# A change to a kernel

A Trainium2 kernel in raw Bass. Each change is traced through the code before it is run; then its result is given, and at the end why.

## The inputs

From the reference program:

~~~python
kernel_name = 'mk_flamingo_gated_d2_seqx_r8_9b3e4b'
~~~

The reference program's inputs, by name, type and shape:

~~~text
x: float32 [16, 128, 256]
ctx_2048: float32 [16, 128, 256]
mask_BxS2_if1: int32 [16, 128]
g_xattn: float32 [2]
g_ffn: float32 [2]
L0_xattn_ln_w: float32 [256]
L0_xattn_ln_b: float32 [256]
L0_xattn_wq: float32 [2048, 256]
L0_xattn_wq_scale: float32 []
L0_xattn_q_in_scale: float32 [256]
L0_xattn_wqx: float32 [2048, 256]
L0_xattn_wqx_scale: float32 []
L0_xattn_qx_in_scale: float32 [256]
L0_xattn_wk: float32 [1024, 256]
L0_xattn_wk_scale: float32 []
L0_xattn_k_in_scale: float32 [256]
L0_xattn_wv: float32 [1024, 256]
L0_xattn_wv_scale: float32 []
L0_xattn_v_in_scale: float32 [256]
L0_xattn_w_kv_x: float32 [2048, 256]
L0_xattn_qln_w: float32 [128]
L0_xattn_qln_b: float32 [128]
L0_xattn_kln_w: float32 [128]
L0_xattn_kln_b: float32 [128]
L0_xattn_qxln_w: float32 [128]
L0_xattn_qxln_b: float32 [128]
L0_xattn_kxln_w: float32 [128]
L0_xattn_kxln_b: float32 [128]
L0_xattn_wproj: float32 [256, 4096]
L0_xattn_proj_w_scale: float32 []
L0_xattn_proj_in_scale: float32 []
L0_xattn_proj_smooth: float32 [4096]
L0_ffn_gate_w: float32 [704, 256]
L0_ffn_up_w: float32 [704, 256]
L0_ffn_down_w: float32 [256, 704]
L0_ffn_gate_s: float32 [704]
L0_ffn_up_s: float32 [704]
L0_ffn_down_s: float32 [256]
L1_xattn_w_q: float32 [256, 256]
L1_xattn_w_k: float32 [64, 256]
L1_xattn_w_v: float32 [64, 256]
L1_xattn_w_o: float32 [256, 256]
L1_xattn_b_o: float32 [256]
L1_ffn_w_gate: float32 [256, 8]
L1_ffn_w1: float32 [8, 256, 1024]
L1_ffn_w2: float32 [8, 1024, 256]
~~~

## The kernel

This version passes the check below. Parts that the changes do not touch are left out, as marked.

~~~python
from contextlib import ExitStack
import numpy as np
import concourse.bass as bass
from concourse import mybir
F32 = mybir.dt.float32
FR = mybir.dt.float32r
BF16 = mybir.dt.bfloat16
I32 = mybir.dt.int32
U32 = mybir.dt.uint32
U16 = mybir.dt.uint16
ALU = mybir.AluOpType
ACT = mybir.ActivationFunctionType
AX = mybir.AxisListType.X
NB = 16
S = 128
H = 256
NT = NB * S
EPS = 1e-5
G = 8
N = G * NB
# ... lines 21 to 25 left out
NI = 6
E = 8
CAP = 256
# ... lines 29 to 32 left out
SC1 = float(1 / np.sqrt(8.0))
# ... lines 34 to 37 left out
    at, n = {}, 0
    for name in SMALL:
        at[name] = n
# ... lines 41 to 44 left out
        self.sem, self.n = sem, 0
    def up(self):
        self.n += 1
        return self.sem, 1
    def at(self):
        return self.sem, self.n
def build(nc, x, xctxT, maskT, maskrow, small, wqT, wqxT, wkT, wvT, wkvT, smooth, wprojT, gateT, upT, downT, downs,
          w1q, w1k, w1v, w1o, bo, wgate, w1, w2, out):
    AT, NSMALL = small_columns()
    ctx = ExitStack()
    with ctx:
        def sem(name):
            return ctx.enter_context(nc.semaphore("s_" + name))
# ... lines 58 to 60 left out
            def sb(name, shape, dt=F32):
                return stack.enter_context(nc.sbuf_tensor(name, shape, dt))
# ... lines 63 to 65 left out
        PA = psum("PA", [128, 1024])
        B1 = psum("B1", [128, 512])
        B2 = psum("B2", [128, 512])
        SS = psum("SS", [128, 512])
        PO = psum("PO", [128, 2, 512])
        PC = psum("PC", [128, 512])
        PT = PC[:, 256:512].bitcast(BF16)
        POa, POb = PO[:, 0, :], PO[:, 1, :]
        PAh = [PA[:, 0:512], PA[:, 512:1024]]
        sb = sbt(ctx)
        X = sb("X", [128, NB, H])
        sm = sb("sm", [128, NSMALL])
        identf = sb("identf", [128, 128])
        identb = sb("identb", [128, 128], BF16)
        negib = sb("negib", [128, 128], BF16)
# ... lines 81 to 83 left out
        XF = ZX[:, 0]
# ... lines 85 to 87 left out
        th = sb("th", [128, 4])
# ... lines 89 to 97 left out
        acs, vs, ps = Steps(s_act), Steps(s_dve), Steps(s_pool)
# ... lines 99 to 163 left out
        sb = sbt(att0)
# ... lines 165 to 174 left out
        sb = sbt(early)
# ... lines 176 to 178 left out
        sb = sbt(att0)
        PH1 = sb("PH1", [128, 4, H], FR)
# ... lines 181 to 209 left out
        half = sb("half", [128, 12])
# ... lines 211 to 223 left out
        s_S, s_mx, s_ST, s_ex, s_LO, s_y0, s_ys, s_rb, s_T2, s_rt, s_C, s_add = (
            sem(n) for n in ("S", "mx", "ST", "ex", "LO", "y0", "ys", "rb", "T2", "rt", "C", "add"))
# ... lines 226 to 775 left out
        def pool_weights_proj(p, g):
            p.wait_ge(s_ph, g + 1)
            p.tensor_tensor(PLo[g % 2][:].rearrange("p c n -> p (c n)"), WR[:], PH[g % 2][:].rearrange("p c n -> p (c n)"),
                            ALU.subtract).then_inc(s_pl, 1)
        def pool_rstd(p, i):
            j, h = divmod(i, 2)
            if h:
                v_ = vv[j % 2][:]
                p.wait_ge(s_red, 2 * j + 2)
                p.tensor_scalar(v_, v_, 1.0 / 128, EPS, ALU.mult, ALU.add).then_inc(*ps.up())
                p.wait_ge(*ps.at())
                p.tensor_tensor(yy[j % 2][:], v_, half[:], ALU.pow).then_inc(s_rstd, 1)
        def pool_rounded(p, i):
            p.wait_ge(s_ys, i + 1)
            p.tensor_tensor(RB[i % 2][:], YS[:], M[:], ALU.subtract).then_inc(s_rb, 1)
        def pool_attention_0(p):
            p.memset(identf[:], 0.0).then_inc(*ps.up())
# ... lines 793 to 795 left out
            p.memset(half[:], -0.5).then_inc(*ps.up())
# ... lines 797 to 838 left out
        sb = sbt(ctx)
# ... lines 840 to 846 left out
        zrow = nc.dram_tensor("zrow", [NT, H], F32, kind="Internal").ap()
        eout = nc.dram_tensor("eout", [2 * NT, H], F32, kind="Internal").ap()
# ... lines 849 to 855 stand in the diff
        qsc = nc.dram_tensor("qsc", [3, H, NT], BF16, kind="Internal").ap()
        ksc = nc.dram_tensor("ksc", [3, 64, NT], BF16, kind="Internal").ap()
        QPART = (0, 0, 1, 0, 2, 1)
        KPART = (0, 1, 0, 2, 0, 1)
        NP = len(QPART)
        ffn0 = ExitStack()
        sb = sbt(ffn0)
        DS = sb("DS", [128, H])
# ... lines 864 to 867 left out
        XL = sb("XL", [128, 2, NT], FR)
        GH = sb("GH", [128, 2, 2, INTER], FR)
        GL = sb("GL", [128, 2, 2, INTER], FR)
        DW = sb("DW", [128, NI, H])
        T16 = sb("T16", [128, 4096])
        WQ = sb("WQ", [128, 2, H])
        QS2 = [T16[:, 1536 * i:1536 * i + 1536].bitcast(BF16).rearrange("p (t z n) -> p t z n", t=2, z=3) for i in range(2)]
        RQ = [T16[:, 3072 + 512 * i:3584 + 512 * i] for i in range(2)]
        WK = sb("WK", [128, 2, 64])
# ... lines 877 to 883 stand in the diff
        mrow = HD[1][:].rearrange("p n t -> p (n t)")[:, 0:NT].bitcast(I32)
        mrf = mrow.bitcast(F32)
        bank = {0: (SS, POa), 1: (POb, PC)}
        s_f, s_gh, s_gl0, s_gl1, s_fd, s_dw = (sem(n) for n in ("f", "gh", "gl0", "gl1", "fd", "dw"))
        s_xh, s_xld, s_xlp = (sem(n) for n in ("xh", "xld", "xlp"))
# ... lines 889 to 896 stand in the diff
        def layer_root_count(layer, q4):
            return 3 * (layer - 1) + q4 + 1
        def layer_norm_count(layer, q4):
            return 4 * (layer - 1) + q4 + 1
        def after_attention_0(e):
            e.wait_ge(s_add, N)
            e.wait_ge(s_xf, 6)
        def sp_feed_forward_0(sp):
# ... lines 905 to 910 left out
            sp.dma_start(DS[:], downs.broadcast_to([128, H])).then_inc(s_fd, 16)
# ... lines 912 to 916 left out
            sp.dma_start(mrow, maskrow.broadcast_to([128, NT])).then_inc(s_row, 16)
            sp.dma_start(mcol[:], maskT).then_inc(s_row, 16)
            sp.dma_start(BO[:], bo.broadcast_to([128, H])).then_inc(s_row, 16)
            for q4 in range(4):
                if q4 < 2:
                    sp.wait_ge(s_kv, q4 + 1)
                    sp.dma_start(CT[q4], xc[:, :, 512 * q4 + 1024:512 * q4 + 1536]).then_inc(s_ct[q4 + 2], 16)
                sp.wait_ge(s_kl, q4 + 1)
                if q4:
# ... lines 926 to 932 stand in the diff
        def pe_gate_up(pe, q4, n):
            i = NI * q4 + n
            m = 128 if n < 5 else 64
            q = slice(512 * q4, 512 * q4 + 512)
# ... lines 937 to 949 left out
        def pe_down(pe, q4):
            for j in range(4):
                b = 4 * q4 + j
                ps_ = (B1, B2)[b % 2]
# ... lines 954 to 956 left out
                if j == 0:
                    pe.wait_ge(s_hd, NI * q4 + NI)
                if b >= 2:
                    pe.wait_ge(s_fx, b - 1)
                for n in range(NI):
                    m = 128 if n < 5 else 64
                    t = pe.matmul(ps_[:, 0:H], HD[q4 % 2][0:m, n, 128 * j:128 * j + 128], DW[0:m, n, :], start=n == 0,
                                  stop=n == NI - 1)
                t.then_inc(s_down, 1)
        def pe_keys_values(pe, q4):
            ct = CT[q4 % 2]
            if q4 == 0:
                pe.wait_ge(s_wkv, 32)
# ... lines 970 to 976 stand in the diff
            for j in range(4):
                for c in range(2):
                    t = pe.matmul(PAh[1][:, 64 * j:64 * j + 64], ct[:, c, 128 * j:128 * j + 128], WV[:, c, :], start=c == 0,
                                  stop=c == 1)
            t.then_inc(s_kv, 1)
        def pe_last_turn(pe):
            pe.wait_ge(s_lnorm, layer_norm_count(1, 3))
            for c, ps_ in ((0, B1), (1, B2)):
                for j in range(4):
                    t = pe.transpose(ps_[:, 128 * j:128 * j + 128], z_of(12 + j)[:, 128 * c:128 * c + 128], identf[:])
                t.then_inc(s_tz, 1)
        def pe_query_turn(pe, q4):
# ... lines 989 to 995 stand in the diff
                pe.wait_ge(s_qr, 2 * q4)
            for c, ps_ in enumerate((B1[:], B2[:]) if q4 == 3 else PAh):
                for j in range(4):
                    t = pe.transpose(ps_[:, 128 * j:128 * j + 128], z_of(4 * q4 + j)[:, 128 * c:128 * c + 128], identf[:])
# ... lines 1000 to 1031 left out
        def act_parts(a, q4):
            q = slice(512 * q4, 512 * q4 + 512)
            a.wait_ge(s_xf, 2 * q4 + 2)
            a.activation(XH[:, :, q], XF[:, :, q], ACT.Copy).then_inc(s_xh, 1)
        def act_silu(a, q4, n):
# ... lines 1037 to 1041 left out
            a.activation(SG[i % 2][0:m, :], bank[i % 2][0][0:m, :], ACT.Silu,
                         scale=sm[0:m, AT["gate_s"] + n:AT["gate_s"] + n + 1]).then_inc(s_silu, 1)
        def act_keys_values(a, q4):
            ks = KS[q4 % 2]
            a.wait_ge(s_kk, q4 + 1)
            if q4 >= 2:
                a.wait_ge(s_ks, 16 * (q4 - 1))
            a.activation(ks[:, 0, :], PAh[0][0:64, :], ACT.Copy).then_inc(s_ka, 1)
# ... lines 1050 to 1059 stand in the diff
                a.activation(XF[:, c, 1536:2048], ps_[:], ACT.Copy).then_inc(s_xf, 1)
            act_parts(a, 3)
        def act_query_turn(a, q4):
            for c, ps_ in enumerate((B1[:], B2[:]) if q4 == 3 else PAh):
# ... lines 1064 to 1067 left out
                a.activation(XF[:, c, 512 * q4:512 * q4 + 512], ps_, ACT.Copy).then_inc(s_qxt, 1)
        def act_query_proj(a, q4):
            qs = QS2[q4 % 2]
            if q4 == 0:
                a.wait_ge(s_kv, 4)
                a.wait_ge(s_ks, 64)
            if q4 >= 2:
                a.wait_ge(s_qst[q4 - 2], 32)
            for ti, ps_ in enumerate((SS[:], POa) if q4 == 3 else PAh):
                a.wait_ge(s_qp, 2 * q4 + ti + 1)
                a.activation(qs[:, ti, 0, :], ps_, ACT.Copy).then_inc(s_qpa, 1)
                a.wait_ge(s_qr, 2 * q4 + ti + 1)
                a.activation(qs[:, ti, 1, :], RQ[ti], ACT.Copy).then_inc(s_qpa, 1)
        def act_feed_forward_0(a):
            after_attention_0(a)
            a.wait_ge(s_f, 32)
            for n in range(2):
                a.activation(GH[:, n], GR[:, n], ACT.Copy).then_inc(s_gh, 1)
# ... lines 1086 to 1101 left out
        def dve_parts(v, q4):
            q = slice(512 * q4, 512 * q4 + 512)
            v.wait_ge(s_xh, q4 + 1)
            v.tensor_tensor(XL[:, :, q], XF[:, :, q], XH[:, :, q], ALU.subtract).then_inc(s_xld, 1)
# ... lines 1106 to 1112 left out
            v.scalar_tensor_tensor(out=HD[q4 % 2][0:m, n, :], in0=bank[i % 2][1][0:m, :],
                                   scalar=sm[0:m, AT["up_s"] + n:AT["up_s"] + n + 1], in1=SG[i % 2][0:m, :], op0=ALU.mult,
                                   op1=ALU.mult).then_inc(s_hd, 1)
        def dve_keys_values(v, q4):
            ks = KS[q4 % 2]
            v.wait_ge(s_ka, 2 * q4 + 1)
# ... lines 1119 to 1129 stand in the diff
            v.wait_ge(*vs.at())
            v.tensor_scalar(mrf, mrf, 0.0, NEG, ALU.is_equal, ALU.mult).then_inc(*vs.up())
            v.wait_ge(*vs.at())
            v.wait_ge(s_caus, 1)
            v.tensor_tensor(MS[:], mrf.rearrange("p (b m) -> p b m", m=128),
                            caus[:].unsqueeze(1).broadcast_to([128, NB, 128]), ALU.add).then_inc(*vs.up())
            v.tensor_copy(mcf[:], mcol[:]).then_inc(*vs.up())
            v.wait_ge(*vs.at())
            v.tensor_scalar(mcf[:], mcf[:], 0.0, NEG, ALU.is_equal, ALU.mult)
            v.tensor_scalar(BO[:], BO[:], th[:, 1:2], None, ALU.mult).then_inc(s_mask, 1)
# ... lines 1140 to 1151 left out
        def dve_down(v, q4):
            for j in range(4):
                b = 4 * q4 + j
                v.wait_ge(s_down, b + 1)
                v.tensor_tensor(X[:, b, :], (B1, B2)[b % 2][:, 0:H], X[:, b, :], ALU.add).then_inc(s_fx, 1)
            v.wait_ge(s_fx, 4 * q4 + 4)
        def dve_query_proj(v, q4):
            qs = QS2[q4 % 2]
            for ti, ps_ in enumerate((SS[:], POa) if q4 == 3 else PAh):
                v.wait_ge(s_qpa, 4 * q4 + 2 * ti + 1)
                v.tensor_tensor(RQ[ti], ps_, qs[:, ti, 0, :], ALU.subtract).then_inc(s_qr, 1)
                v.wait_ge(s_qpa, 4 * q4 + 2 * ti + 2)
                v.tensor_tensor(qs[:, ti, 2, :], RQ[ti], qs[:, ti, 1, :], ALU.subtract).then_inc(s_ql, 1)
        def dve_feed_forward_0(v):
            after_attention_0(v)
            v.wait_ge(s_gh, 1)
            v.tensor_tensor(GL[:, 0], GR[:, 0], GH[:, 0], ALU.subtract).then_inc(s_gl0, 1)
# ... lines 1169 to 1171 left out
            v.tensor_scalar(DS[:], DS[:], th[:, 2:3], None, ALU.mult).then_inc(*vs.up())
# ... lines 1173 to 1202 left out
                            QS2[q4 % 2][:, ti]).then_inc(s_qst[q4], 16)
        def pool_parts(p, q4):
# ... lines 1205 to 1214 stand in the diff
        def pool_feed_forward_0(p):
            after_attention_0(p)
# ... lines 1217 to 1230 stand in the diff
            pool_query_stores(p, 0)
            pool_layer_root(p, 2, 2)
# ... lines 1233 to 1235 left out
        att1 = ExitStack()
        sb = sbt(att1)
# ... lines 1238 to 1266 stand in the diff
        def heads_at(i):
            b, d = divmod(i, 4)
            return b, 2 * d, slice(128 * b, 128 * b + 128)
        def after_feed_forward_0(e):
            e.wait_ge(s_ql, 8)
        def sp_next_rows(sp, k):
# ... lines 1273 to 1278 stand in the diff
            sp.dma_start(WG[:], wgate.rearrange("(c p) n -> p c n", p=128)).then_inc(s_wog, 16)
            sp.wait_ge(s_mask, 1)
            for q4 in range(4):
                sp.wait_ge(s_qst[q4], 32)
                for half in range(2):
                    for z in range(NP):
                        r0 = 64 * half + 8 * z
                        src = qsc[QPART[z]].rearrange("(a h d) t -> h d a t", h=2, d=8)[half]
# ... lines 1287 to 1292 stand in the diff
                                 trif.unsqueeze(1).broadcast_to([128, NT * H // 128 // 128, 128])).then_inc(s_z, 16)
                if n - 2 in NEXT:
                    sp_next_rows(sp, NEXT[n - 2])
        def pe_raw(pe, i):
# ... lines 1297 to 1303 stand in the diff
                pe.wait_ge(s_qg[b // 4], 16 * 2 * NP)
            for half in range(2):
                pe.matmul(PAh[half], identb[:], MS[:, b, :].unsqueeze(1).broadcast_to([128, 4, 128]), start=True, stop=False)
            for n in range(8):
                half, g2, pp = n // 4, n // 2 % 2, n % 2
                r = slice(64 * half, 64 * half + 8)
# ... lines 1310 to 1375 stand in the diff
                pe.wait_ge(s_mx, N + N1)
                pe.wait_ge(s_ex, N + N1)
            else:
                pe.wait_ge(s_lnorm, 8 + b // 4 + 1)
                pe.wait_ge(s_add, N + b + 5)
                if b:
                    pe.wait_ge(s_lg, b)
# ... lines 1383 to 1390 left out
                t = pe.matmul(next_bank(b)[:, 256:256 + E], XF[:, c, 128 * b:128 * b + 128], WG[:, c, :], start=c == 0, stop=c == 1)
            t.then_inc(s_lgp, 1)
# ... lines 1393 to 1445 stand in the diff
                         ACT.Copy).then_inc(s_xt, 1)
# ... lines 1447 to 1493 stand in the diff
                v.wait_ge(s_mask, 1)
            v.tensor_tensor(X[:, b, :], X[:, b, :], BO[:], ALU.add).then_inc(s_add, 1)
        def dve_logits(v, b):
            v.wait_ge(s_lgp, b + 1)
            v.tensor_copy(LG[:, b, :], next_bank(b)[:, 256:256 + E]).then_inc(s_lg, 1)
        def dve_next_root(v, k):
            v.wait_ge(s_add, N + next_bs[k][-1] + 1)
# ... lines 1501 to 1510 left out
        def dve_routing_constants(v):
# ... lines 1512 to 1514 left out
            for n_, dst in enumerate((order[:], bcol[:], pcol[:], spare[:].rearrange("p e z -> p (e z)"))):
                v.wait_ge(s_rcp, n_ + 2)
# ... lines 1517 to 1538 stand in the diff
                    dve_next_root(v, NEXT[n])
                if n - 2 in NEXT:
                    dve_next_scale(v, NEXT[n - 2])
                if n < N1:
# ... lines 1543 to 1559 stand in the diff
            p.memset(trif, 1.0).then_inc(*ps.up())
            p.wait_ge(*ps.at())
# ... lines 1562 to 1568 left out
        def pool_attention_1(p):
            after_feed_forward_0(p)
# ... lines 1571 to 1581 stand in the diff
        kv_stack.close()
        moe = ExitStack()
        sb = sbt(moe)
        slots = sb("slots", [128, CAP], BF16)
# ... lines 1586 to 1594 left out
        A = XF.rearrange("p c t -> p (c t)").bitcast(BF16)[:, 0:NB * CAP].rearrange("p (b s) -> p b s", s=CAP)
# ... lines 1596 to 1598 left out
        DH, DL = ([sb(f"DT{n}{i}", [128, 2, CAP], FR) for i in range(2)] for n in "HL")
        W1H, W1L = ([sb(f"W1{n}{i}", [128, 2, FF], FR) for i in range(2)] for n in "HL")
        W2H, W2L = ([sb(f"W2{n}{i}", [128, 8, H], FR) for i in range(2)] for n in "HL")
        HF = [sb(f"HF{i}", [128, 2, CAP]) for i in range(2)]
        HH, HL = (sb(f"HT{n}", [128, 8, CAP], FR) for n in "HL")
        EO = [sb(f"EO{i}", [128, 2, H]) for i in range(2)]
        GA = XF.rearrange("p c t -> p (c t)").rearrange("p (b h) -> p b h", h=H)
        MX, SUM, KEEP, LOC, WGT = (rm[:, i, :] for i in range(5))
# ... lines 1607 to 1619 stand in the diff
            return ap.unsqueeze(1).broadcast_to([128, NB, E])
        def after_attention_1(e):
            e.wait_ge(s_lg, NB)
            e.wait_ge(s_xt, NB)
        def sp_load_w(sp, x_):
            i = x_ % 2
            if x_ >= 2:
                sp.wait_ge(s_wl, F16 + 2 * (x_ - 1))
                sp.wait_ge(s_w3, F16 + 2 * (x_ - 1))
            sp.dma_start(W1[i][:], w1[x_].rearrange("(c p) n -> p c n", p=128)).then_inc(s_e[i], 16)
            sp.dma_start(W2[i][:], w2[x_].rearrange("(c p) n -> p c n", p=128)).then_inc(s_e[i], 16)
        def sp_experts(sp):
# ... lines 1632 to 1641 left out
            for q4 in range(4):
                sp.wait_ge(s_fx, F16 + E + q4 + 1)
                sp.dma_start(ov[:, 4 * q4:4 * q4 + 4, :], X[:, 4 * q4:4 * q4 + 4, :]).then_inc(s_out, 16)
            sp.wait_ge(s_out, 64)
        def pe_routing(pe):
            pe.wait_ge(s_oh, 1)
# ... lines 1648 to 1650 left out
            t.then_inc(s_who, 1)
            pe.wait_ge(s_oh, 2)
            for b in range(NB):
                pe.wait_ge(s_A, b + 1)
# ... lines 1655 to 1657 left out
            t.then_inc(s_who, 1)
        def pe_tokens_turn(pe, x_):
            i = x_ % 2
            pe.wait_ge(s_d[i], 32 * (x_ // 2 + 1))
            if x_:
                pe.wait_ge(s_lg, F16 + x_)
# ... lines 1664 to 1668 left out
        def pe_hidden_1(pe, x_, f2):
            i, n = x_ % 2, 4 * x_ + f2
            ps_ = (SS, B1)[n % 2]
            if f2 == 0:
                pe.wait_ge(s_wl, F16 + 2 * x_ + 2)
                pe.wait_ge(s_lg, F16 + x_ + 1)
            if n >= 2:
                pe.wait_ge(s_silu, F24 + n - 1)
# ... lines 1677 to 1683 left out
        def pe_output(pe, x_):
            i = x_ % 2
            if x_:
                pe.wait_ge(s_fx, F16 + x_)
            pe.wait_ge(s_w3, F16 + 2 * x_ + 2)
            for ff in range(8):
                if ff % 2 == 0:
                    pe.wait_ge(s_hd, F24 + 4 * x_ + ff // 2 + 1)
                for s2 in range(2):
                    ps_ = (B2, PC)[s2]
# ... lines 1694 to 1749 left out
        def dve_routing(v):
            v.tensor_reduce(MX, LG[:], AX, ALU.max).then_inc(*vs.up())
            v.wait_ge(*vs.at())
            v.tensor_tensor(LG[:], LG[:], bc(MX), ALU.subtract).then_inc(s_sub, 1)
            v.wait_ge(s_sub, 1)
# ... lines 1755 to 1758 left out
            v.tensor_reduce(MX, OH[:], AX, ALU.max).then_inc(*vs.up())
            v.wait_ge(*vs.at())
            v.tensor_tensor(OHB, OH[:], bc(MX), ALU.is_equal).then_inc(s_oh, 1)
            v.wait_ge(s_oh, 1)
            v.tensor_tensor(R[:, :, 0, :], OHB, bc(bcol[:]), ALU.mult)
            v.tensor_scalar(R[:, :, 1, :], OHB, pcol[:, 0:1], None, ALU.mult).then_inc(s_oh, 1)
            v.wait_ge(s_who, 1)
            v.tensor_tensor(OH[:], locs.rearrange("p (b e) -> p b e", e=E), OHB, ALU.mult).then_inc(*vs.up())
            v.wait_ge(*vs.at())
            v.tensor_reduce(LOC, OH[:], AX, ALU.add).then_inc(*vs.up())
            v.wait_ge(*vs.at())
            v.wait_ge(s_slots, 1)
            for b in range(NB):
                v.tensor_scalar(A[:, b, :], slots[:], rm[:, 3, b:b + 1], None, ALU.is_equal).then_inc(s_A, 1)
            v.wait_ge(s_who, 2)
            for z in range(2):
# ... lines 1775 to 1777 left out
                v.scalar_tensor_tensor(out=TI[:, :, z], in0=w[:, 0:E], scalar=128.0, in1=TU[:, :, z], op0=ALU.mult,
                                       op1=ALU.add).then_inc(*vs.up())
            v.wait_ge(*vs.at())
            v.tensor_copy(gidx[:], TI[:]).then_inc(s_idx, 1)
            for z in range(2):
                v.tensor_tensor(TU[:, :, z], who[z][:, 2 * E:3 * E], spare[:, :, z], ALU.mult).then_inc(*vs.up())
            v.tensor_tensor(TI[:], TI[:], spare[:], ALU.add).then_inc(*vs.up())
            v.wait_ge(*vs.at())
            v.tensor_tensor(TI[:], TI[:], TU[:], ALU.subtract).then_inc(*vs.up())
            v.wait_ge(*vs.at())
            v.tensor_copy(sidx[:], TI[:]).then_inc(s_idx, 1)
            v.wait_ge(s_exp, 1)
            v.tensor_reduce(SUM, L2[:], AX, ALU.add).then_inc(*vs.up())
            v.wait_ge(*vs.at())
            v.reciprocal(SUM, SUM).then_inc(*vs.up())
            v.wait_ge(*vs.at())
            v.tensor_scalar(SUM, SUM, th[:, 3:4], None, ALU.mult).then_inc(*vs.up())
            v.tensor_scalar(KEEP, LOC, float(CAP), None, ALU.is_lt).then_inc(*vs.up())
            v.wait_ge(*vs.at())
            v.tensor_tensor(WGT, SUM, KEEP, ALU.mult).then_inc(s_wgt, 1)
        def dve_split_w(v, x_):
            i = x_ % 2
            if x_ >= 2:
                v.wait_ge(s_gate, F24 + 4 * (x_ - 1))
            for z in range(2):
                h, l, r = (w[i][:].rearrange("p c n -> p (c n)")[:, 1024 * z:1024 * z + 1024] for w in (W1H, W1L, W1))
                v.wait_ge(s_wh, F16 + 4 * x_ + z + 1)
                v.tensor_tensor(l, r, h, ALU.subtract).then_inc(s_wl, 1)
        def dve_tokens(v, x_):
            i = x_ % 2
            v.wait_ge(s_xt, F16 + x_ + 1)
            if x_ >= 2:
                v.wait_ge(s_gate, F24 + 4 * (x_ - 1))
            v.tensor_tensor(DL[i][:].rearrange("p c s -> p (c s)"), POa, DH[i][:].rearrange("p c s -> p (c s)"),
                            ALU.subtract).then_inc(s_lg, 1)
# ... lines 1813 to 1819 stand in the diff
        def dve_output(v, x_):
            i = x_ % 2
            v.wait_ge(s_down, F16 + x_ + 1)
            if x_ >= 2:
                v.wait_ge(s_st[i], 32 * (x_ // 2))
            v.tensor_copy(EO[i][:, 0, :], B2[:, 0:H])
            v.tensor_copy(EO[i][:, 1, :], PC[:, 0:H]).then_inc(s_fx, 1)
        def dve_experts(v):
# ... lines 1828 to 1838 left out
            v.wait_ge(s_wgt, 1)
# ... lines 1840 to 1845 left out
        def pool_gather(p, x_):
            i = x_ % 2
            if x_ == 0:
                p.wait_ge(s_idx, 1)
                p.wait_ge(s_zr, 16 * NB)
            if x_ >= 2:
                p.wait_ge(s_nt, F16 + x_ - 1)
# ... lines 1853 to 1855 left out
        def pool_split_w(p, x_):
            i = x_ % 2
            if x_ >= 2:
                p.wait_ge(s_down, F16 + x_ - 1)
            for z in range(2):
                h, l, r = (w[i][:].rearrange("p c n -> p (c n)")[:, 1024 * z:1024 * z + 1024] for w in (W2H, W2L, W2))
                p.wait_ge(s_wh, F16 + 4 * x_ + z + 3)
                p.tensor_tensor(l, r, h, ALU.subtract).then_inc(s_w3, 1)
        def pool_scatter(p, x_):
            i = x_ % 2
            p.wait_ge(s_fx, F16 + x_ + 1)
            if x_ == 0:
                p.wait_ge(s_idx, 2)
# ... lines 1869 to 1872 left out
        def pool_experts(p):
# ... lines 1874 to 1876 left out
            p.tensor_copy(slots[:], si[:]).then_inc(s_slots, 1)
# ... lines 1878 to 1921 left out
def lay_out(a):
# ... lines 1923 to 1931 left out
    p0, p1 = "L0_xattn_", "L1_xattn_"
# ... lines 1933 to 1965 left out
~~~

## The check

Each version is built for the chip and then run in the instruction-level simulator with its race detector on. The run must end, and the outputs must be finite and agree with the reference within bounds. A version can fail by a data race, a semaphore race, a deadlock, NaN or inf, wrong values, a read of memory that it has not written, or a refusal by the build. The simulator fills memory that was never written with NaN and refuses most reads of bytes that still belong to an earlier tile.

## Change 1, to the kernel above

~~~diff
--- before.py
+++ after.py
@@ -849,7 +849,8 @@
         kv_stack = ExitStack()
         sb = sbt(kv_stack)
         K6 = sb("K6", [128, G, NT], BF16)
-        VS = sb("VS", [128, NB, G, 18])
+        VS = sb("VS", [128, NB, G, 9])
+        ones1 = sb("ones1", [128, 128], BF16)
         MS = sb("MS", [128, NB, 128], BF16)
         mcf = sb("mcf", [128, NB])
         BO = sb("BO", [128, H])
@@ -877,7 +878,6 @@
         WV = sb("WV", [128, 2, 64])
         CT = [T16[:, 1024 * i:1024 * i + 1024].rearrange("p (c n) -> p c n", c=2) for i in range(2)]
         KS = [T16[0:64, 2048 + 768 * i:2816 + 768 * i].bitcast(BF16).rearrange("p (z n) -> p z n", z=3) for i in range(2)]
-        VR = [sb(f"VR{i}", [128, 256], FR) for i in range(2)]
         RK = HD[1][:].rearrange("p n t -> p (n t)")[0:64, NT:NT + 512]
         caus = sb("caus", [128, 128])
         mcol = sb("mcol", [128, NB], I32)
@@ -889,8 +889,8 @@
         s_gate, s_up, s_silu, s_hd, s_down, s_fx = (sem(n) for n in ("gate", "up", "silu", "hd", "down", "fx"))
         s_wkv, s_wq, s_row = (sem(n) for n in ("wkv", "wq", "row"))
         s_ct = [sem(f"ct{i}") for i in range(4)]
-        s_kk, s_kv, s_ka, s_kr, s_kl, s_kvr, s_klo, s_kvs, s_ks, s_kg = (
-            sem(n) for n in ("kk", "kv", "ka", "kr", "kl", "kvr", "klo", "kvs", "ks", "kg"))
+        s_kk, s_kv, s_ka, s_kr, s_kl, s_kvr, s_ks, s_kg = (
+            sem(n) for n in ("kk", "kv", "ka", "kr", "kl", "kvr", "ks", "kg"))
         s_vone, s_caus, s_mask = (sem(n) for n in ("vone", "caus", "mask"))
         s_qtt, s_qxt, s_qp, s_qpa, s_qr, s_ql = (sem(n) for n in ("qtt", "qxt", "qp", "qpa", "qr", "ql"))
         s_qst = [sem(f"qst{i}") for i in range(4)]
@@ -926,7 +926,10 @@
                     sp.wait_ge(s_ks, 16 * q4)
                 sp.dma_start(ksc[:, :, 512 * q4:512 * q4 + 512].rearrange("a f t -> f a t"), KS[q4 % 2]).then_inc(s_ks, 16)
             sp.wait_ge(s_ks, 64)
+            sp.wait_ge(s_vone, 2)
             for half in range(2):
+                sp.dma_start(K6[64 * half + 48:64 * half + 49, :, :].rearrange("o g (b t) -> o (g b) t", t=128),
+                             ones1[:]).then_inc(s_kg, 16)
                 for z in range(NP):
                     r0 = 64 * half + 8 * z
                     sp.dma_start(K6[r0:r0 + 8, :, :], ksc[KPART[z]].rearrange("(g d) t -> d g t", d=8)).then_inc(s_kg, 16)
@@ -970,7 +973,7 @@
             pe.wait_ge(s_ct[q4], 16)
             if q4:
                 pe.wait_ge(s_kr, q4)
-                pe.wait_ge(s_klo, q4)
+                pe.wait_ge(s_kvr, q4)
             for c in range(2):
                 t = pe.matmul(PAh[0][0:64, :], WK[:, c, :], ct[:, c, :], start=c == 0, stop=c == 1)
             t.then_inc(s_kk, 1)
@@ -989,7 +992,7 @@
             pe.wait_ge(s_lnorm, layer_norm_count(2, q4))
             if q4 == 0:
                 pe.wait_ge(s_kr, 4)
-                pe.wait_ge(s_klo, 4)
+                pe.wait_ge(s_kvr, 4)
             elif q4 == 3:
                 pe.wait_ge(s_fx, 16)
             else:
@@ -1050,10 +1053,8 @@
             a.wait_ge(s_kr, q4 + 1)
             a.activation(ks[:, 1, :], RK, ACT.Copy).then_inc(s_ka, 1)
             a.wait_ge(s_kv, q4 + 1)
-            if q4 >= 2:
-                a.wait_ge(s_kvs, q4 - 1)
-                a.wait_ge(s_klo, q4 - 1)
-            a.activation(VR[q4 % 2][:], PAh[1][:, 0:256], ACT.Copy).then_inc(s_kvr, 1)
+            a.activation(VS[:, 4 * q4:4 * q4 + 4, :, 0:8], PAh[1][:, 0:256].rearrange("p (b g d) -> p b g d", g=G, d=8),
+                         ACT.Copy).then_inc(s_kvr, 1)
         def act_last_turn(a):
             for c, ps_ in ((0, B1), (1, B2)):
                 a.wait_ge(s_tz, 6 + c + 1)
@@ -1119,11 +1120,6 @@
             v.tensor_tensor(RK, PAh[0][0:64, :], ks[:, 0, :], ALU.subtract).then_inc(s_kr, 1)
             v.wait_ge(s_ka, 2 * q4 + 2)
             v.tensor_tensor(ks[:, 2, :], RK, ks[:, 1, :], ALU.subtract).then_inc(s_kl, 1)
-            v.wait_ge(s_kvr, q4 + 1)
-            if q4 == 0:
-                v.wait_ge(s_vone, 2)
-            v.tensor_tensor(VS[:, 4 * q4:4 * q4 + 4, :, 9:17], PAh[1][:, 0:256].rearrange("p (b g d) -> p b g d", g=G, d=8),
-                            VR[q4 % 2][:].rearrange("p (b g d) -> p b g d", g=G, d=8), ALU.subtract).then_inc(s_klo, 1)
         def dve_masks(v):
             v.wait_ge(s_row, 48)
             v.tensor_copy(mrf, mrow).then_inc(*vs.up())
@@ -1205,10 +1201,6 @@
             q = slice(512 * q4, 512 * q4 + 512)
             p.wait_ge(s_xh, q4 + 1)
             p.tensor_tensor(XL[:, :, q], XF[:, :, q], XH[:, :, q], ALU.subtract).then_inc(s_xlp, 1)
-        def pool_values_upper(p, q4):
-            p.wait_ge(s_kvr, q4 + 1)
-            p.tensor_copy(VS[:, 4 * q4:4 * q4 + 4, :, 0:8], VR[q4 % 2][:].rearrange("p (b g d) -> p b g d", g=G, d=8)).then_inc(
-                s_kvs, 1)
         def pool_layer_root(p, layer, q4):
             p.wait_ge(s_lguess, layer_root_count(layer, q4))
             root_rounds(p, ps, range(4 * q4, 4 * q4 + 4), s_lroot)
@@ -1217,14 +1209,12 @@
             p.wait_ge(s_gh, 2)
             p.tensor_tensor(GL[:, 1], GR[:, 1], GH[:, 1], ALU.subtract).then_inc(s_gl1, 1)
             pool_parts(p, 1)
-            for z in range(2):
-                p.memset(VS[:, :, :, 8 + 9 * z:9 + 9 * z], 1.0 - z).then_inc(s_vone, 1)
+            p.memset(VS[:, :, :, 8:9], 1.0).then_inc(s_vone, 1)
+            p.memset(ones1[:], 1.0).then_inc(s_vone, 1)
             p.memset(caus[:], 0.0).then_inc(*ps.up())
             p.wait_ge(*ps.at())
             p.affine_select(out=caus[:], in_=caus[:], compare_op=ALU.is_ge, fill=NEG, base=0, pattern=[[-1, 128]],
                             channel_multiplier=1).then_inc(s_caus, 1)
-            for q4 in range(4):
-                pool_values_upper(p, q4)
             pool_parts(p, 3)
             pool_layer_root(p, 2, 0)
             pool_layer_root(p, 2, 1)
@@ -1238,29 +1228,26 @@
         Q6 = sb("Q6", [128, 16, NT], BF16)
         WO = sb("WO", [128, 2, H])
         WG = sb("WG", [128, 2, E])
-        VP = [sb(f"VP{i}", [128, 9, 128], FR) for i in range(2)]
-        OTS = [sb(f"OTS{i}", [128, 512]) for i in range(2)]
         AO = [sb(f"AO{i}", [128, H]) for i in range(2)]
         AOT = sb("AOT", [128, 2, 128])
-        OS = sb("OS", [128, 4, 4, 9])
-        rl = sb("rl", [128, 4, 4])
-        P1 = [sb(f"P1{i}", [128, 1024]) for i in range(2)]
-        PH1 = [sb(f"PE1{i}", [128, 2, 512], FR) for i in range(2)]
-        PL1 = [sb(f"PL1{i}", [128, 2, 512], FR) for i in range(2)]
-        mx1 = [sb(f"mxb{i}", [128, 8], BF16) for i in range(2)]
+        rl = sb("rl", [128, 32])
+        P1 = [sb(f"P1{i}", [128, 1024]) for i in range(3)]
+        mxb = [sb(f"mxb{i}", [128, 32], BF16) for i in range(2)]
+        MT = [sb(f"MT{i}", [32, 128], BF16) for i in range(2)]
         ti = sb("ti", [128, 128], I32)
         trif = ti[:].bitcast(F32)
         OT = [B1, B2]
-        TR = [SS, PC]
         STB = PO[:].rearrange("p a n -> p (a n)")
         N1 = NB * 4
         s_wog = sem("wog")
         s_qg = [sem(f"qg{i}") for i in range(4)]
-        s_vpz, s_vp, s_sel, s_hi, s_lo, s_ot1, s_oe = (sem(n) for n in ("vpz", "vp", "sel", "hi", "lo", "ot1", "oe"))
+        s_sel, s_ot1, s_oe = (sem(n) for n in ("sel", "ot1", "oe"))
+        s_mt, s_mte = sem("mt"), sem("mte")
+        s_mr = [sem("mr0"), sem("mr1")]
         s_nt, s_xt, s_lgp, s_lg, s_zr = (sem(n) for n in ("nt", "xt", "lgp", "lg", "zr"))
         s_rcp, s_rcd, s_z = sem("rcp"), sem("rcd"), sem("z")
         next_bs = [range(0, 4), range(4, 8), range(8, 12), range(12, 15), range(15, 16)]
-        NEXT = {23: 0, 39: 1, 55: 2, 67: 3, 71: 4}
+        NEXT = {27: 0, 43: 1, 59: 2, 71: 3, 75: 4}
         def every(n, k, first, limit):
             i = (n - first) // k
             return i if n >= first and (n - first) % k == 0 and i < limit else None
@@ -1273,6 +1260,11 @@
             sp.wait_ge(s_lnorm, 8 + k + 1)
             for b in next_bs[k]:
                 sp.dma_start(zrow[128 * b:128 * b + 128, :], z_of(b)).then_inc(s_zr, 16)
+        def sp_maxima(sp, b):
+            sp.wait_ge(s_mte, b + 1)
+            for half in range(2):
+                sp.dma_start(Q6[64 * half + 48:64 * half + 49, :, 128 * b:128 * b + 128],
+                             MT[b % 2][16 * half:16 * half + 16, :]).then_inc(s_mr[b % 2], 16)
         def sp_attention_1(sp):
             sp.wait_ge(s_down, 16)
             sp.dma_start(WO[:], w1o.rearrange("(c p) n -> p c n", p=128)).then_inc(s_wog, 16)
@@ -1287,6 +1279,9 @@
                         sp.dma_start(Q6[r0:r0 + 8, :, 512 * q4:512 * q4 + 512], src[:, :, 512 * q4:512 * q4 + 512]).then_inc(
                             s_qg[q4], 16)
             for n in range(N1 + 14):
+                b = every(n, 4, 5, NB)
+                if b is not None:
+                    sp_maxima(sp, b)
                 if n == 40:
                     sp.wait_ge(s_rcp, 6)
                     sp.dma_start(eout[0:NT, :].rearrange("(p r) h -> p (r h)", p=128).rearrange("p (n f) -> p n f", f=128),
@@ -1297,7 +1292,7 @@
             b, g0, tok_ = heads_at(i)
             if i == 0:
                 pe.wait_ge(s_mask, 1)
-                pe.wait_ge(s_kg, 16 * 2 * NP)
+                pe.wait_ge(s_kg, 16 * 2 * (NP + 1))
             else:
                 pe.wait_ge(s_mx, N + i)
             if i % 16 == 0:
@@ -1310,66 +1305,58 @@
                 t = pe.matmul(PA[:, 128 * n:128 * n + 128], Q6[r, 2 * (g0 + g2) + pp, tok_], K6[r, g0 + g2, tok_],
                               start=False, stop=n % 4 == 3)
             t.then_inc(s_S, 1)
+        def pe_max_turn(pe, b):
+            pe.wait_ge(s_mx, N + 4 * b + 4)
+            if b:
+                pe.wait_ge(s_mte, b)
+            if b >= 3:
+                pe.wait_ge(s_oe, b - 2)
+            pe.matmul(SS[0:32, 256:384], mxb[b % 2][:], negib[:], start=True, stop=True).then_inc(s_mt, 1)
         def pe_shifted_1(pe, i):
             b, g0, tok_ = heads_at(i)
-            pe.wait_ge(s_mx, N + i + 1)
+            if i % 4 == 0:
+                pe.wait_ge(s_mr[b % 2], 32 * (b // 2 + 1))
             if i:
                 pe.wait_ge(s_ex, N + i)
-            for n in range(8):
-                pe.matmul(STB[:, 128 * n:128 * n + 128], mx1[i % 2][:, n:n + 1].broadcast_to([128, 128]), negib[:],
-                          start=n % 4 == 0, stop=False)
             for half in range(2):
-                r = slice(64 * half, 64 * half + 8 * NP)
+                r = slice(64 * half, 64 * half + 8 * NP + 1)
                 for g2 in range(2):
                     g = g0 + g2
                     o = 512 * half + 256 * g2
-                    t = pe.matmul(STB[:, o:o + 256], K6[r, g, tok_], Q6[r, 2 * g:2 * g + 2, tok_], start=False, stop=g2 == 1)
+                    t = pe.matmul(STB[:, o:o + 256], K6[r, g, tok_], Q6[r, 2 * g:2 * g + 2, tok_], start=True, stop=True)
             t.then_inc(s_ST, 1)
         def pe_weigh_1(pe, i):
             b, g0, tok_ = heads_at(i)
-            u = i // 2
-            ps_ = OT[u % 2]
-            vp = VP[b % 2][:].rearrange("p g n -> p (g n)")
-            pe.wait_ge(s_lo, i + 1)
-            if i % 4 == 0:
-                pe.wait_ge(s_vp, b + 1)
-            if u >= 2 and i % 2 == 0:
-                pe.wait_ge(s_rt, N + u - 1)
-            for g2 in range(2):
+            pe.wait_ge(s_sel, i + 1)
+            if i % 4 == 0 and b >= 2:
+                pe.wait_ge(s_y0, N + b - 1)
+            for n in range(8):
+                half, g2, pp = n // 4, n // 2 % 2, n % 2
                 g = g0 + g2
-                o = 128 * (g + 1) - 32 * (g % 4)
-                n = slice(256 * g2, 256 * g2 + 256)
-                pe.matmul(ps_[:], vp[:, o:o + 128], PH1[i % 2][:, :, n], start=g % 4 == 0, stop=False)
-                t = pe.matmul(ps_[:], vp[:, o:o + 128], PL1[i % 2][:, :, n], start=False, stop=g % 4 == 3)
+                o = 9 * (4 * g + 2 * pp + half)
+                t = pe.matmul(OT[b % 2][:, o:o + 9], P1[i % 3][:, 128 * n:128 * n + 128], VS[:, b, g, :], start=True, stop=True)
             t.then_inc(s_LO, 1)
-        def pe_turn_1(pe, u):
-            b = u // 2
-            pe.wait_ge(s_rt, N + u + 1)
-            if u % 2 == 0 and b:
+        def pe_out_turn(pe, b):
+            pe.wait_ge(s_y0, N + b + 1)
+            pe.wait_ge(s_mte, min(b + 3, NB))
+            if b:
                 pe.wait_ge(s_oe, b)
-            if u % 2 and b:
-                pe.wait_ge(s_add, N + b)
-            if u % 2 and b >= 5:
-                pe.wait_ge(s_lg, b - 4)
-            for j in range(4):
-                pp, half = divmod(j, 2)
-                o = 256 * half + 128 * pp
-                t = pe.transpose(TR[u % 2][:, 128 * j:128 * j + 128], OTS[u % 2][:, o:o + 128], identf[:])
-            t.then_inc(s_T2, 1)
-        def pe_out_turn(pe, b):
-            pe.wait_ge(s_y0, N + 2 * b + 2)
             for c in range(2):
-                t = pe.transpose(TR[0][:, 128 * c:128 * c + 128], AO[b % 2][:, 128 * c:128 * c + 128], identf[:])
+                t = pe.transpose(SS[:, 128 * c:128 * c + 128], AO[b % 2][:, 128 * c:128 * c + 128], identf[:])
             t.then_inc(s_ot1, 1)
         def pe_out_proj(pe, b):
             pe.wait_ge(s_oe, b + 1)
             if b == 0:
                 pe.wait_ge(s_wog, 32)
+            else:
+                pe.wait_ge(s_add, N + b)
+            if b >= 5:
+                pe.wait_ge(s_lg, b - 4)
             for c in range(2):
-                t = pe.matmul(TR[1][:, 0:H], AOT[:, c, :], WO[:, c, :], start=c == 0, stop=c == 1)
+                t = pe.matmul(PC[:, 0:H], AOT[:, c, :], WO[:, c, :], start=c == 0, stop=c == 1)
             t.then_inc(s_C, 1)
         def next_bank(b):
-            return (PAh[0], PAh[1], POa, POb)[b - 12] if b >= 12 else TR[1]
+            return (PAh[0], PAh[1], POa, POb)[b - 12] if b >= 12 else PC
         def pe_next_turn(pe, b):
             if b >= 12:
                 pe.wait_ge(s_lnorm, 8 + 3 + (b == 15) + 1)
@@ -1393,53 +1380,50 @@
         def pe_attention_1(pe):
             after_feed_forward_0(pe)
             for n in range(N1 + 14):
-                b = every(n, 4, 29, NB - 4)
+                b = every(n, 4, 33, NB - 4)
                 if b is not None:
                     pe_logits(pe, b)
-                b = every(n, 4, 10, NB)
+                b = every(n, 4, 14, NB)
                 if b is not None:
                     pe_out_turn(pe, b)
-                u = every(n, 2, 7, 2 * NB)
-                if u is not None:
-                    pe_turn_1(pe, u)
-                if 0 <= n - 2 < N1:
-                    pe_shifted_1(pe, n - 2)
-                if 0 <= n - 4 < N1:
-                    pe_weigh_1(pe, n - 4)
-                b = every(n, 4, 11, NB)
+                b = every(n, 4, 5, NB)
+                if b is not None:
+                    pe_max_turn(pe, b)
+                if 0 <= n - 7 < N1:
+                    pe_shifted_1(pe, n - 7)
+                if 0 <= n - 9 < N1:
+                    pe_weigh_1(pe, n - 9)
+                b = every(n, 4, 15, NB)
                 if b is not None:
                     pe_out_proj(pe, b)
                 if n < N1:
                     pe_raw(pe, n)
-                b = every(n, 4, 28, NB - 4)
+                b = every(n, 4, 32, NB - 4)
                 if b is not None:
                     pe_next_turn(pe, b)
             for b in range(NB - 4, NB):
                 pe_next_turn(pe, b)
             for b in range(NB - 4, NB):
                 pe_logits(pe, b)
+        def act_max_turned(a, b):
+            a.wait_ge(s_mt, b + 1)
+            if b >= 2:
+                a.wait_ge(s_mr[b % 2], 32 * (b // 2))
+            a.activation(MT[b % 2][:], SS[0:32, 256:384], ACT.Copy).then_inc(s_mte, 1)
         def act_expo_1(a, i):
             b = i // 4
             if i == 0:
                 a.wait_ge(s_qst[2], 32)
                 a.wait_ge(s_qst[3], 32)
             a.wait_ge(s_ST, N + i + 1)
-            if i >= 2:
-                a.wait_ge(s_lo, i - 1)
-            a.activation(P1[i % 2][:], STB, ACT.Exp, bias=mcf[:, b:b + 1], scale=SC1).then_inc(s_ex, 1)
-        def act_upper(a, i):
-            a.wait_ge(s_sel, i + 1)
-            if i >= 2:
-                a.wait_ge(s_LO, N + i - 1)
-            a.activation(PH1[i % 2][:].rearrange("p a n -> p (a n)"), P1[i % 2][:], ACT.Copy).then_inc(s_hi, 1)
-        def act_evac_out(a, u):
-            a.wait_ge(s_LO, N + 2 * u + 2)
-            a.activation(OTS[u % 2][:], OT[u % 2][:], ACT.Copy).then_inc(s_rt, 1)
+            if i >= 3:
+                a.wait_ge(s_LO, N + i - 2)
+            a.activation(P1[i % 3][:], STB, ACT.Exp, bias=mcf[:, b:b + 1], scale=SC1).then_inc(s_ex, 1)
         def act_out_turn(a, b):
             a.wait_ge(s_ot1, b + 1)
             if b:
                 a.wait_ge(s_C, N + b)
-            a.activation(AOT[:].rearrange("p c n -> p (c n)"), TR[0][:, 0:256], ACT.Copy).then_inc(s_oe, 1)
+            a.activation(AOT[:].rearrange("p c n -> p (c n)"), SS[:, 0:256], ACT.Copy).then_inc(s_oe, 1)
         def act_next_turn(a, b):
             a.wait_ge(s_nt, b + 1)
             a.activation(XF[:, :, 128 * b:128 * b + 128], next_bank(b)[:, 0:256].rearrange("p (c n) -> p c n", c=2),
@@ -1447,47 +1431,38 @@
         def act_attention_1(a):
             after_feed_forward_0(a)
             for n in range(N1 + 14):
-                u = every(n, 2, 6, 2 * NB)
-                if u is not None:
-                    act_evac_out(a, u)
-                b = every(n, 4, 10, NB)
+                b = every(n, 4, 5, NB)
+                if b is not None:
+                    act_max_turned(a, b)
+                b = every(n, 4, 14, NB)
                 if b is not None:
                     act_out_turn(a, b)
-                if 0 <= n - 3 < N1:
-                    act_upper(a, n - 3)
-                if 0 <= n - 2 < N1:
-                    act_expo_1(a, n - 2)
-                b = every(n, 4, 28, NB - 4)
+                if 0 <= n - 7 < N1:
+                    act_expo_1(a, n - 7)
+                b = every(n, 4, 32, NB - 4)
                 if b is not None:
                     act_next_turn(a, b)
             for b in range(NB - 4, NB):
                 act_next_turn(a, b)
         def dve_maximum_1(v, i):
+            b, d = divmod(i, 4)
             v.wait_ge(s_S, N + i + 1)
-            if i >= 2:
-                v.wait_ge(s_ST, N + i - 1)
-            v.tensor_reduce(mx1[i % 2][:], PA[:].rearrange("p (j m) -> p j m", m=128), AX, ALU.max).then_inc(s_mx, 1)
-        def dve_lower(v, i):
-            v.wait_ge(s_hi, i + 1)
-            v.tensor_tensor(PL1[i % 2][:].rearrange("p a n -> p (a n)"), P1[i % 2][:],
-                            PH1[i % 2][:].rearrange("p a n -> p (a n)"), ALU.subtract).then_inc(s_lo, 1)
-        def dve_normalise(v, u):
-            b, hb = divmod(u, 2)
-            t4 = TR[u % 2][:].rearrange("p (j g c) -> p j g c", g=4, c=32)
-            v.wait_ge(s_T2, N + u + 1)
-            v.tensor_copy(OS[:], t4[:, :, :, 0:9]).then_inc(*vs.up())
-            v.wait_ge(*vs.at())
-            v.tensor_tensor(OS[:], t4[:, :, :, 9:18], OS[:], ALU.add).then_inc(*vs.up())
-            v.wait_ge(*vs.at())
-            v.reciprocal(rl[:], OS[:, :, :, 8]).then_inc(*vs.up())
-            v.wait_ge(*vs.at())
-            if hb == 0 and b >= 2:
+            if d == 0 and b >= 2:
+                v.wait_ge(s_mt, b - 1)
+            v.tensor_reduce(mxb[b % 2][:].rearrange("p (h a) -> p h a", h=2)[:, :, 4 * d:4 * d + 4],
+                            PA[:].rearrange("p (h a m) -> p h a m", h=2, m=128), AX, ALU.max).then_inc(s_mx, 1)
+        def dve_normalise(v, b):
+            o = OT[b % 2][:, 0:288].rearrange("p (h c) -> p h c", c=9)
+            v.wait_ge(s_LO, N + 4 * b + 4)
+            v.reciprocal(rl[:], o[:, :, 8]).then_inc(*vs.up())
+            v.wait_ge(*vs.at())
+            if b >= 2:
                 v.wait_ge(s_ot1, b - 1)
-            o = AO[b % 2][:, 128 * hb:128 * hb + 128].rearrange("p (g j d) -> p j g d", j=4, d=8)
-            v.tensor_tensor(o, OS[:, :, :, 0:8], rl[:].unsqueeze(3).broadcast_to([128, 4, 4, 8]), ALU.mult).then_inc(s_y0, 1)
+            v.tensor_tensor(AO[b % 2][:].rearrange("p (h d) -> p h d", d=8), o[:, :, 0:8],
+                            rl[:].unsqueeze(2).broadcast_to([128, 32, 8]), ALU.mult).then_inc(s_y0, 1)
         def dve_residual_1(v, b):
             v.wait_ge(s_C, N + b + 1)
-            v.scalar_tensor_tensor(out=X[:, b, :], in0=TR[1][:, 0:H], scalar=th[:, 1:2], in1=X[:, b, :], op0=ALU.mult,
+            v.scalar_tensor_tensor(out=X[:, b, :], in0=PC[:, 0:H], scalar=th[:, 1:2], in1=X[:, b, :], op0=ALU.mult,
                                    op1=ALU.add).then_inc(*vs.up())
             v.wait_ge(*vs.at())
             if b == 0:
@@ -1517,22 +1492,16 @@
                 v.tensor_copy(dst, ti[:, 0:dst.shape[1]]).then_inc(s_rcd, 1)
         def dve_attention_1(v):
             after_feed_forward_0(v)
-            for vp in VP:
-                t = v.tensor_scalar(vp[:].rearrange("p g n -> p (g n)"), identf[:, 0:1].broadcast_to([128, 1152]), 0.0, None,
-                                    ALU.mult)
-            t.then_inc(s_vpz, 1)
             for n in range(N1 + 14):
                 if n == 40:
                     dve_routing_constants(v)
-                b = every(n, 4, 29, NB - 4)
+                b = every(n, 4, 33, NB - 4)
                 if b is not None:
                     dve_logits(v, b)
-                u = every(n, 2, 7, 2 * NB)
-                if u is not None:
-                    dve_normalise(v, u)
-                if 0 <= n - 3 < N1:
-                    dve_lower(v, n - 3)
-                b = every(n, 4, 11, NB)
+                b = every(n, 4, 13, NB)
+                if b is not None:
+                    dve_normalise(v, b)
+                b = every(n, 4, 15, NB)
                 if b is not None:
                     dve_residual_1(v, b)
                 if n in NEXT:
@@ -1543,17 +1512,9 @@
                     dve_maximum_1(v, n)
             for b in range(NB - 4, NB):
                 dve_logits(v, b)
-        def pool_values(p, b):
-            if b == 0:
-                p.wait_ge(s_klo, 4)
-                p.wait_ge(s_kvs, 4)
-                p.wait_ge(s_vpz, 1)
-            if b >= 2:
-                p.wait_ge(s_LO, N + 4 * b - 4)
-            p.tensor_copy(VP[b % 2][:, 1:9, 0:18], VS[:, b]).then_inc(s_vp, 1)
         def pool_select(p, i):
             p.wait_ge(s_ex, N + i + 1)
-            p1 = P1[i % 2][:].rearrange("p (h n) -> p h n", n=128)
+            p1 = P1[i % 3][:].rearrange("p (h n) -> p h n", n=128)
             p.affine_select(out=p1, in_=p1, compare_op=ALU.is_ge, fill=0.0, base=0, pattern=[[0, 8], [1, 128]],
                             channel_multiplier=-1).then_inc(s_sel, 1)
         def pool_routing_constants(p):
@@ -1571,11 +1532,8 @@
             for n in range(N1 + 14):
                 if n == 40:
                     pool_routing_constants(p)
-                b = every(n, 4, 0, NB)
-                if b is not None:
-                    pool_values(p, b)
-                if 0 <= n - 2 < N1:
-                    pool_select(p, n - 2)
+                if 0 <= n - 7 < N1:
+                    pool_select(p, n - 7)
                 if n in NEXT and NEXT[n] <= 2:
                     pool_layer_root(p, 3, NEXT[n])
         att1.close()
@@ -1607,13 +1565,13 @@
         OHB = R[:, :, 2, :]
         locs = POa[:, 0:128]
         who = (B2[:, 0:3 * E], PC[:, 0:3 * E])
-        s_slots, s_sub, s_exp, s_oh, s_A, s_who, s_idx, s_wgt = (
-            sem(n) for n in ("slots", "sub", "exp", "oh", "A", "who", "idx", "wgt"))
+        s_slots, s_sub, s_exp, s_oh, s_A, s_who, s_idx, s_wgt, s_hi = (
+            sem(n) for n in ("slots", "sub", "exp", "oh", "A", "who", "idx", "wgt", "hi"))
         s_e = [sem("e0"), sem("e1")]
         s_d = [sem("d0"), sem("d1")]
         s_st = [sem("st0"), sem("st1")]
         s_out = sem("out")
-        F24, F16, A64 = 4 * NI, NB, N1
+        F24, F16 = 4 * NI, NB
         def bc(ap):
             return ap.unsqueeze(2).broadcast_to([128, NB, E])
         def be(ap):
@@ -1813,7 +1771,7 @@
         def dve_hidden_lower(v, x_, f2):
             n = 4 * x_ + f2
             hh, hl = (w[:, 2 * f2:2 * f2 + 2, :].rearrange("p f s -> p (f s)") for w in (HH, HL))
-            v.wait_ge(s_hi, A64 + n + 1)
+            v.wait_ge(s_hi, n + 1)
             if x_ and f2 == 0:
                 v.wait_ge(s_down, F16 + x_)
             v.tensor_tensor(hl, HF[n % 2][:].rearrange("p f s -> p (f s)"), hh, ALU.subtract).then_inc(s_hd, 1)
~~~

### Trace

**Step 1. Hunks in order.**
- 849: VS shrinks to [128,16,8,9]; new `ones1` [128,128] bf16.
- 877, 889: VR, `s_klo`, `s_kvs` go.
- 926: SP writes ones into K6 rows 48 and 112, on `s_kg`.
- 970, 989: PE waits on `s_kvr` instead of `s_klo`.
- 1050, 1119, 1205, 1217: ACT copies values from PAh[1] straight into VS; the DVE low half and Pool upper copy go; `s_vone` now counts the VS ones and `ones1`.
- 1238: att1 loses VP, OTS, PH1, PL1, OS; gains a third P1, `mxb`, `MT`, `s_mt`, `s_mte`, `s_mr`; NEXT moves by 4.
- 1273, 1287: `sp_maxima` writes Q6 rows 48 and 112.
- 1297 to 1393: PE gains `pe_max_turn`, a 49-row shifted matmul, weighing with P1 stationary into OT, turn in SS, projection in PC.
- 1393 to 1571: ACT, DVE, Pool schedules follow.
- 1607, 1813: `s_hi` is created in moe and counts from 0; A64 goes.

**Step 2. Ones row.** Does PE read K6 row 48 before it is written? `p.memset(ones1[:], 1.0).then_inc(s_vone, 1)` is the second increment; SP has `sp.wait_ge(s_vone, 2)`. Each half issues one ones DMA and 6 gathers, so 2*7*16 = 224, and PE waits `16 * 2 * (NP + 1)` = 224. The destination [1,128,128] and source [128,128] both hold 16384 elements; g stride 2048 = 16*128, so (g b) merges. The destination keeps one partition in dim 0, as the Trainium skill demands on its DMA page. Ranks differ; whether the builder insists on equal ranks is not printed. That is a residual risk, not a finding.

**Step 3. VS.** ACT writes columns 0:8, Pool writes column 8; bytes are disjoint. PE reads VS in `pe_weigh_1`: PE has passed `s_kvr` 4 in `pe_query_turn` at q4 = 0, and the `s_kg` wait carries `s_vone` 2. PAh[1] reuse: for q4 = 1 PE waits kvr 1, the only remaining reader of that half being ACT. Both key readers end with `s_kr`. Closed by `pe.wait_ge(s_kvr, q4)`.

**Step 4. Maxima layout.** PA column n = 4*half+2*g2+pp. The reduce takes [128,2,4,128] to [128,2,4], stored in mxb column 16*half+4d+2*g2+pp. The matmul mxb.T @ negib gives [32,128] holding minus max, row 16*half+slot. Q6 slot is 2*(g0+g2)+pp = 4d+2*g2+pp, which agrees. MT rows 16..31 go to partition 112. The shifted matmul uses rows 0:49 and 64:113: K6 row one times Q6 row minus max. Q gathers write only rows 0..47 and 64..111, so nothing overwrites it. Both rows are written before the read.

**Step 5. Handshakes of the maxima.** mxb: block b=2 waits `s_mt` 1, the turn of b=0. MT: ACT at b=2 waits `s_mr[0]` 32, at b=15 `s_mr[1]` 224; seven earlier uses of 32 make 224. PE at b=0 waits mr0 32, at b=15 256. Could two DMAs in flight mix on one semaphore? The pair of b+2 is issued after `s_mte` b+3, which ACT raises only after the pair of b has fully counted. Full multiples of 32 are always awaited, so no partial count is mistaken for landing.

**Step 6. SS bank.** Can PE write it while ACT reads? `pe_max_turn` b at n=5+4b: earlier turns are max up to b-1 (`s_mte` b) and out turns up to b-3, at 2+4b (`s_oe` b-2). `pe_out_turn` b at 14+4b: max turns up to b+2 at 13+4b, `s_mte` b+3, plus `s_oe` b. At b=15 the min gives 16. Every read is closed before each write.

**Step 7. PO, P1, OT.** STB: `s_ex` N+i guards the rewrite. Each bank holds two one-matmul groups in disjoint columns; `start=True` twice clears bits, not data (the Trainium skill, PSUM page), and nothing accumulates. P1[i%3] at i=3 waits LO N+1, the weigh of 0. OT column o = 9*(4g+2pp+half) ends at 288; the old head order was j = 2pp+half, the same. OT reuse at b=2 waits y0 N+1, normalise of b=0. In normalise, only `o` is PSUM; `rl` is SBUF. `rl` rewriting lies behind the residual's `vs.at()` wait at n=15+4b, which follows the reading op in DVE order.

**Step 8. PC.** Projection b waits `s_add` N+b and, from b=5, `s_lg` b-4. At b=5, n=35: the next turn of 0 ran at 32, its logits at 33, `s_lg` 1. The next turn of b waits `s_add` N+b+5, the residual b+4 at 31+4b. At n=75 projection 15 waits lg 11; next turn 11 comes at 76. Closed.

**Step 9. Deadlock.** n=5: max turn 0 needs mx 4, raised by DVE at n=3. n=7: shifted 0 needs SP, which follows ACT at n=5. n=13: normalise 0 needs LO 4, weigh 3 at n=12. n=15: residual 0 needs projection 0 at PE n=15, before raw 15. n=40: SP waits `s_rcp` 6; maxima of b=8 went out at 37, Pool reaches 40 after select 32, which needs only b=8. Last: weigh 63 at 72, normalise 73, out turn 74, projection 75, root k=4 at 75 after that residual, scale at 77, inside range(78). NEXT[27]=0 needs blocks 0..3; residual 3 is at n=27, earlier in the body. No cycle appears.

**Step 10. Space reused.** att1 overlies ffn0. Q6 is 65536 bytes; mxb now falls near 83136 and MT ends near 83776, written without the `s_qst` 2 and 3 wait that `act_expo_1` holds. Would that hit QS2 in T16, still being stored? Printed buffers before T16 give DS 1024, XL 16384, GH and GL 22528, DW 6144 = 46080; lines 864 to 867 are left out. HD must hold 24576 (two of 6*512 fp32), and XH is of XL's shape; if both stand there T16 begins at 87040 or above. That rests on lines not printed; nothing printed shows an overlap.

**Step 11. Removed names.** `s_lo`, `s_vp`, `TR`, `A64` uses and the attention-1 uses of `s_T2` vanish with their waits; `s_hi` is made again in moe and waited as n+1, consistent with a count from 0. After `s_lg` 16, all MT reads have landed, since PE waited both `s_mr` totals.

**Step 12. Forecast.** No fault was reached. The riskiest new access is the Q6 row 48 write by DMA from MT and its read by the 49-row matmul, closed by `pe.wait_ge(s_mr[b % 2], 32 * (b // 2 + 1))`. Left over are a possible refusal of the unequal-rank DMA shapes and the unseen ffn0 offsets. A pass is expected.

Verdict before the run: it passes the check (chance of passing: 77 in 100).

### Result

The version failed with a data race.

~~~text
RaceCondition: Single-core race (core 0)
WRITE(HD1) without proper synchronization with prior op READ(HD1) which is DVE instruction #1760, but this WRITE is only synchronized with DVE instructions through #1759.
Prior Instruction I-19807 : DVE TensorTensor wait:S[s_ka]>=2 out=[dt.bfloat16@T16_set+5120:[[8192, 64], [1, 512]]] in=[dt.float32@HD1_set+2048:[[3072, 64], [1, 512]], dt.bfloat16@T16_set+4608:[[8192, 64], [1, 512]]] op=AluOpType.subtract  update:S[s_kl]++1
Current Instruction I-19812 : DVE TensorTensor wait:S[s_ka]>=3 out=[dt.float32@HD1_set+2048:[[3072, 64], [1, 512]]] in=[dt.float32@PA_set:[[1024, 64], [1, 512]], dt.bfloat16@T16_set+5632:[[8192, 64], [1, 512]]] op=AluOpType.subtract  update:S[s_kr]++1
~~~

## Trying a fix

Both instructions are in `dve_keys_values`. The prior one, DVE #1760, waits `s_ka` >= 2 and raises `s_kl`: the q4 = 0 subtraction that reads `RK`, which is HD[1] from element 2048. The current one waits `s_ka` >= 3 and raises `s_kr`: the q4 = 1 write of the same `RK`. It is ordered only through #1759. Before the change, the low-half op followed the read and raised `s_klo`; PE waited on it before the next keys, so `s_kk`, then `s_ka`, carried its completion back to DVE. The change deleted that op and put `s_kvr` in PE's wait, which comes from ACT and does not depend on `s_kl`. Queue order alone is no completion. A repair must order each `RK` write behind the previous `s_kl`. A DVE wait on q4 does this directly for blocks 1 to 3; PE need not be delayed, as it overwrites nothing which that read uses.

~~~diff
--- before.py
+++ after.py
@@ -1118,4 +1118,6 @@
             ks = KS[q4 % 2]
             v.wait_ge(s_ka, 2 * q4 + 1)
+            if q4:
+                v.wait_ge(s_kl, q4)
             v.tensor_tensor(RK, PAh[0][0:64, :], ks[:, 0, :], ALU.subtract).then_inc(s_kr, 1)
             v.wait_ge(s_ka, 2 * q4 + 2)
~~~

At q4 = 1, 2 and 3 the new wait counts exactly the earlier blocks' `s_kl` increments, all issued before it, so it orders the read and cannot deadlock. No buffer changes size. After the last block, later DVE waits on `vs` or `s_fx` likely cover the reuse of HD[1]. The first race may have hidden others: the unequal DMA shapes already passed the build, but the reused ffn0 space and the maxima path remain untested. Chance of passing: 77 in 100.

The patched version passed the check.

The run confirms that the added wait removes the reported race and that no further fault shows in the simulator; the patched version was not run on a chip. The wait on `s_kl` cures the fault: it orders just the missing pair and gives up no part of the change. The forecast's cover for the later reuse of HD[1] is a guess at left-out lines, marked "likely"; the run found no race there but does not show which wait gives it.

## Why change 1 failed

The deciding rule comes from the message: the detector does not take DVE program order as ordering a write after a read, so each rewrite of `RK` needs a wait that carries the completion of its last reader. Before the change, `s_klo` carried it, by way of PE and ACT, back to DVE.

The remaining `pe.wait_ge(s_kr, q4)` reaches only the op that writes `RK`. At q4 = 2 and 3, ACT's wait for `s_ks` at 16*(q4-1) covers only `s_kl` q4-1, one read short. The try's words that `s_kvr` does not depend on `s_kl` are exact only for its first count: counts 2 to 4 carry `s_kl` 1 to 3 through ACT's wait for `s_kr`, still not the latest read.

The same-engine hazard that the Trainium skill's VectorE page measures is a read after a write. Here it is a write after a read, so harm on a chip is unclear, and it was not run there.

The trace in hindsight. Step 3 went wrong. It ended with "Closed by `pe.wait_ge(s_kvr, q4)`" after following only VS and the PSUM halves PAh[1] and PAh[0], as if `s_klo` guarded nothing else. Its words "Both key readers end with `s_kr`" hold for PAh[0] but pass over the later DVE read of RK, which ends with `s_kl`.

Step 11 listed removed names and their waits without tracing `s_klo`, although step 1 had recorded the swap. No step visited the RK pair.

The printed code shows it: the first op of `dve_keys_values` waits only on `s_ka` 2*q4+1; ACT reaches that count through `s_kk`; PE reaches `s_kk` through `s_ct`, `s_kr` and `s_kvr`. None carries the latest `s_kl`.

The two leftovers of step 12, the unequal-rank DMA and the ffn0 offsets, stand unaltered in the patched version, which passed. The sums in step 10 recount correctly.

To carry over. When a removed op's semaphore is dropped or replaced by another, list every op whose completion that count also proved, both the earlier ops on its engine and the ops which those had waited for, and re-trace each single-buffered scratch from its last reader to its next writer, same-engine pairs included.
